# A change to a kernel

A Trainium2 kernel in raw Bass. Each change is traced through the code before it is run; then its result is given, and at the end why.

## The inputs

From the reference program:

~~~python
kernel_name = 'mk_gps_d4_gnn_r32_71f0c4'
~~~

The reference program's inputs, by name, type and shape:

~~~text
x: float32 [625, 512]
src: int32 [10000]
dst: int32 [10000]
edge_attr_8: float32 [10000, 8]
L0_gnn_Wl0: float32 [512, 512]
L0_gnn_bl0: float32 [512]
L0_gnn_Wr0: float32 [512, 512]
L0_gnn_g0: float32 [512]
L0_gnn_b0: float32 [512]
L0_gnn_Wl1: float32 [512, 512]
L0_gnn_bl1: float32 [512]
L0_gnn_Wr1: float32 [512, 512]
L0_gnn_g1: float32 [512]
L0_gnn_b1: float32 [512]
L0_gnn_Wl2: float32 [512, 512]
L0_gnn_bl2: float32 [512]
L0_gnn_Wr2: float32 [512, 512]
L0_gnn_g2: float32 [512]
L0_gnn_b2: float32 [512]
L0_gnn_a_prelu: float32 [1]
L0_mix_w_qkv: float32 [1536, 512]
L0_mix_w_out: float32 [512, 512]
L0_mix_b_out: float32 [512]
L0_ffn_Wr0: float32 [512, 4]
L0_ffn_W1_0: float32 [4, 512, 64]
L0_ffn_b1_0: float32 [4, 64]
L0_ffn_W2_0: float32 [4, 64, 512]
L0_ffn_b2_0: float32 [4, 512]
L0_ffn_Wr1: float32 [512, 8]
L0_ffn_W1_1: float32 [8, 512, 64]
L0_ffn_b1_1: float32 [8, 64]
L0_ffn_W2_1: float32 [8, 64, 512]
L0_ffn_b2_1: float32 [8, 512]
L1_gnn_W_self1: float32 [512, 512]
L1_gnn_W_neigh1: float32 [512, 512]
L1_gnn_b1: float32 [512]
L1_gnn_W_self2: float32 [512, 512]
L1_gnn_W_neigh2: float32 [512, 512]
L1_gnn_b2: float32 [512]
L1_mix_W_in: float32 [512, 512]
L1_mix_b_in: float32 [512]
L1_mix_Wq: float32 [64, 32]
L1_mix_Wk: float32 [64, 32]
L1_mix_Wv: float32 [64, 64]
L1_mix_W_out: float32 [512, 512]
L1_mix_b_out: float32 [512]
L1_ffn_W_f: float32 [1024, 512]
L1_ffn_b_f: float32 [512]
L1_ffn_W_i: float32 [1024, 512]
L1_ffn_b_i: float32 [512]
L1_ffn_W_c: float32 [1024, 512]
L1_ffn_b_c: float32 [512]
L1_ffn_W_o: float32 [1024, 512]
L1_ffn_b_o: float32 [512]
L2_gnn_Wq: float32 [512, 512]
L2_gnn_bq: float32 [512]
L2_gnn_Wk: float32 [512, 512]
L2_gnn_bk: float32 [512]
L2_gnn_Wv: float32 [512, 512]
L2_gnn_bv: float32 [512]
L2_gnn_Wo: float32 [512, 512]
L2_gnn_bo: float32 [512]
L2_mix_w_qkv: float32 [512, 1536]
L2_mix_w_proj: float32 [512, 512]
L2_mix_b_proj: float32 [512]
L2_ffn_gate_w: float32 [8, 512]
L2_ffn_w1: float32 [8, 512, 128]
L2_ffn_b1: float32 [8, 128]
L2_ffn_w2: float32 [8, 128, 512]
L2_ffn_b2: float32 [8, 512]
L2_ffn_sw1: float32 [512, 512]
L2_ffn_sb1: float32 [512]
L2_ffn_sw2: float32 [512, 512]
L2_ffn_sb2: float32 [512]
L3_gnn_W1: float32 [512, 256]
L3_gnn_b1: float32 [256]
L3_gnn_W2: float32 [256, 512]
L3_gnn_b2: float32 [512]
L3_gnn_Wg: float32 [512, 256]
L3_gnn_att_src: float32 [2, 128]
L3_gnn_att_dst: float32 [2, 128]
L3_gnn_bias_g: float32 [256]
L3_gnn_W3: float32 [256, 512]
L3_gnn_b3: float32 [512]
L3_mix_Wq: float32 [512, 512]
L3_mix_bq: float32 [512]
L3_mix_Wk: float32 [512, 512]
L3_mix_bk: float32 [512]
L3_mix_Wv: float32 [512, 512]
L3_mix_bv: float32 [512]
L3_mix_Wo: float32 [512, 512]
L3_mix_bo: float32 [512]
L3_mix_gamma: float32 [512]
L3_mix_beta: float32 [512]
L3_ffn_router_w: float32 [512, 8]
L3_ffn_router_b: float32 [8]
L3_ffn_Wi: float32 [8, 512, 2048]
L3_ffn_Wh: float32 [8, 512, 2048]
L3_ffn_b: float32 [8, 2048]
L3_ffn_Wo: float32 [8, 512, 512]
L3_ffn_bo: float32 [8, 512]
~~~

## The kernel

This version passes the check below. Parts that the changes do not touch are left out, as marked.

~~~python
from contextlib import ExitStack
import concourse.bass as bass
from concourse import mybir
F32 = mybir.dt.float32
BF16 = mybir.dt.bfloat16
F16 = mybir.dt.float16
I32 = mybir.dt.int32
U32 = mybir.dt.uint32
ALU = mybir.AluOpType
ACT = mybir.ActivationFunctionType
AX_X = mybir.AxisListType.X
LAST = 8
DONE = {1: "L0.done", 2: "F1.y", 3: "L1.done", 4: "L1f.hs", 5: "L2.done", 6: "L2f.eo1", 7: "L3.done", 8: "L3f.y7"}
N = 625
NT = 5
R = N // NT
D = 512
KC = D // 128
E = 10000
ET = 80
EP = E // ET
H = 8
BIG = 1.0e30
RING = 4
LS_FILL = 8
SLOTS = 4
ROWS = {
# ... lines 28 to 37 left out
ROW_HALVES = sorted(ROWS)
NROWS = max(len(x) for x in ROWS.values())
EBIAS = {2: ["L0_ffn_b2_0", "L0_ffn_b2_1"], 6: ["L2_ffn_b2"], 8: ["L3_ffn_bo"]}
COLS = [("L1_mix_b_in", 4), ("L1_ffn_b_f", 4), ("L1_ffn_b_i", 4), ("L1_ffn_b_o", 4), ("L1_ffn_b_c", 4),
# ... lines 42 to 47 left out
NCOLS = _n
WEIGHTS = [
# ... lines 50 to 81 left out
TILES = [
# ... lines 83 to 118 left out
MADE = [
# ... lines 120 to 143 left out
def kind_of(name):
    return name.split(".")[1].rstrip("0123456789")
def network(nc, io, last):
# ... lines 147 to 156 left out
    for name, k, half in MADE:
# ... lines 158 to 164 left out
    with ExitStack() as ctx:
        def sb(name, shape, dt=F32):
            return ctx.enter_context(nc.sbuf_tensor(name, shape, dt))
        def sem(name):
            return ctx.enter_context(nc.semaphore(name))
        PS = ctx.enter_context(nc.psum_tensor("PS", [128, SLOTS, 1024], F32))
        PSF = PS[:, :, :].rearrange("p s n -> p (s n)")
        ring = sb("ring", [128, RING, 2048])
        BUF = sb("BUF", [128, 10 * 2560])
        X = sb("X", [128, NT, D])
        AC = sb("AC", [128, NT, N])
        AH = sb("AH", [128, NT, N])
# ... lines 177 to 193 left out
        nw = sb("nw", [128, 4, NT])
        nwi = sb("nwi", [128, NT], I32)
        sm = sb("sm", [128, 12, NT, 8])
        smr = sb("smr", [128, 6, NT, 8])
        den = sb("den", [128, NT, 8])
        small = sb("small", [128, 64])
        ls_parts = sb("ls_parts", [128, KC, 32], BF16)
        ls_act = sb("ls_act", [128, 16])
        ls_gate = sb("ls_gate", [128, 20])
        ls_pr = sb("ls_pr", [128, 8])
        ls_2c = sb("ls_2c", [128, 4])
        ls_th = sb("ls_th", [128, 4])
        ls_rest = sb("ls_rest", [128, 4])
        ls_h2 = sb("ls_h2", [128, 4])
        def B(n, count=1):
            return BUF[:, n * 2560:(n + count) * 2560]
        def rowsof(ap, w=D):
            return ap[0:R, 0:NT * w].rearrange("p (t f) -> p t f", t=NT)
        def colsof(ap, k=KC):
            return ap[:, 0:k * N].rearrange("p (c n) -> p c n", c=k)
# ... lines 214 to 223 left out
        out_done = sem("out_done")
        dve_step = sem("dve_step")
        act_step = sem("act_step")
        pool_step = sem("pool_step")
        l1_hot = sem("l1_hot")
        l1_used = sem("l1_used")
        ls_full = sem("ls_full")
        ls_pre = sem("ls_pre")
        ls_sig = sem("ls_sig")
        ls_cell = sem("ls_cell")
        ls_tanh = sem("ls_tanh")
        ls_h = sem("ls_h")
        ls_part = sem("ls_part")
        rk_hot = sem("rk_hot")
        rk_seen = sem("rk_seen")
        rk_cum = sem("rk_cum")
        rk_pos = sem("rk_pos")
        rk_put = sem("rk_put")
        attr_in = sem("attr_in")
# ... lines 243 to 257 left out
        sorted_d = nc.dram_tensor("sorted_edges", (E + 1, 10), F32).ap()
        q_d = nc.dram_tensor("q_nodes", (N, D), F32).ap()
        k_d = nc.dram_tensor("k_nodes", (N, D), F32).ap()
        v_d = nc.dram_tensor("v_nodes", (N, D), F32).ap()
        block = ctx.enter_context(nc.Block())
        def full(stage, i):
            return tile_full, first[stage][0] + i + 1
        def evacd(stage, i=None):
            g0, k = first[stage]
            who, n = evac_at[g0 + (k - 1 if i is None else i)]
            return evac[who], n
        def made(name, n=None):
            kind = kind_of(name)
            k = [m[1] for m in MADE if m[0] == name][0]
            return made_sem[kind], made_at[name] + (k if n is None else n)
        def slot(stage, i):
            return PS[:, (first[stage][0] + i) % SLOTS, :]
        def bank(stage, i):
            return slot(stage, i)[:, 0:512]
        def half_done(half):
            return evacd(DONE[half]) if DONE[half] in first else made(DONE[half])
        def rows_ready(half):
            return rows_in, 16 * (ROW_HALVES.index(half) + 1)
        def ebias_ready(half):
            return ebias_in, 16 * (sorted(EBIAS).index(half) + 1)
        emitted = {}
        def make(ins, name):
            emitted[name] = emitted.get(name, 0) + 1
            ins.then_inc(made_sem[kind_of(name)], 1)
        def took(ins, stage, i):
            emitted[stage] = emitted.get(stage, 0) + 1
            assert emitted[stage] == i + 1
            ins.then_inc(evac[evac_at[first[stage][0] + i][0]], 1)
        def weight(name):
            n = weight_at[name]
            _, k, w, _ = weights[n]
            return ring[:, n % RING, 0:k * w].rearrange("p (k w) -> p k w", k=k)
        def weight_ready(name):
            n = weight_at[name]
            return weight_in[n % RING], 16 * (n // RING + 1)
        class Steps:
            def __init__(self, eng, s):
                self.eng, self.sem, self.n = eng, s, 0
            def done(self, ins):
                self.n += 1
                ins.then_inc(self.sem, 1)
                return self.n
            def after(self, n=None):
                self.eng.wait_ge(self.sem, self.n if n is None else n)
# ... lines 307 to 348 left out
        og = rowsof(B(5), 256)
        sd = sb("sd", [128, 4, NT])
        mxc = sb("mxc", [128, 2, NT])
        lx = AH[:, :, :].rearrange("p a b -> p (a b)")[:, 0:KC * N].rearrange("p (c n) -> p c n", c=KC)
        ls_out = colsof(B(0))
        ls_w = BUF[:, 2560:2560 + 12288].bitcast(BF16).rearrange("p (s j c n) -> p s j c n", s=3, j=4, c=KC)
        ls_turn = BUF[:, 2560 + 12288:2560 + 12800]
        ls_gx = BUF[:, 6 * 2560:6 * 2560 + 16 * N].rearrange("p (g n) -> p g n", g=16)
        ls_sum = PS[:, 0, 0:512]
        @block.sync
        def _(sp):
            with nc.allow_non_contiguous_dma("layouts"):
                sp.dma_start(src_i[0:EP, :, :], io["edges"]).then_inc(edges_in, 16)
                sp.dma_start(X[0:R, :, :], io["x"].rearrange("(t p) f -> p t f", p=R)).then_inc(x_in, 16)
                sp.dma_start(cols[:, :], io["cols"]).then_inc(consts_in, 16)
                sp.dma_start(wr[:, :, :, :], io["routers"]).then_inc(consts_in, 16)
                for n, (name, k, w, user) in enumerate(weights):
                    if n >= RING:
                        old = weights[n - RING][3]
                        if old.startswith("split"):
                            sp.wait_ge(*made("L1f.split", int(old[5:]) + 1))
                        else:
                            sp.wait_ge(*full(old, first[old][1] - 1))
                    sp.dma_start(ring[:, n % RING, 0:k * w].rearrange("p (k w) -> p k w", k=k),
                                 io[name]).then_inc(weight_in[n % RING], 16)
            sp.wait_ge(*half_done(last))
            sp.dma_start(io["out"].rearrange("(t p) f -> p t f", p=R), X[0:R, :, :]).then_inc(out_done, 16)
            sp.wait_ge(out_done, 16)
        @block.gpsimd
        def _(pool):
# ... lines 379 to 392 left out
            def mins(layer):
                tq, tk = colsof(tmpB), rowsof(tmpB)
                for c in range(KC):
                    pool.wait_ge(*evacd(layer + ".q", c))
                    make(nc.gpsimd.tensor_scalar(tq[:, c, :], qT[:, c, :], 0.0, None, ALU.min), layer + ".qmin")
                pool.wait_ge(*made(layer + ".qfm"))
                for t in range(NT):
                    pool.wait_ge(*evacd(layer + ".k", t))
                    make(nc.gpsimd.tensor_scalar(tk[:, t, :], kR[:, t, :], 0.0, None, ALU.min), layer + ".kmin")
            def load_rows(half):
                if half > 1:
                    pool.wait_ge(*half_done(half - 1))
                k = len(ROWS[half]) * D
                j = ROW_HALVES.index(half)
                pool.dma_start(rows[:, :, :].rearrange("p a b -> p (a b)")[:, 0:k],
                               io["rows"][j:j + 1, 0:k].to_broadcast([128, k])).then_inc(rows_in, 16)
                if half in EBIAS:
                    j = sorted(EBIAS).index(half)
                    pool.dma_start(eb[:, :, :], io["ebias"][j]).then_inc(ebias_in, 16)
# ... lines 412 to 428 left out
            if last >= 4:
# ... lines 430 to 435 left out
                st.done(nc.gpsimd.affine_select(out=tri, in_=tri, compare_op=ALU.is_gt, fill=0.0, base=0,
                                                pattern=[[1, EP]], channel_multiplier=-1))
                pool.wait_ge(*evacd("L1f.gx3"))
                pool.dma_start(attr[0:EP, :], io["attr"]).then_inc(attr_in, 16)
                st.after()
# ... lines 441 to 452 left out
                def scatter(it, u):
                    rk.tensor_copy(idx_stage[0:EP, u:u + 1], place[0:EP, bass.ds(it * 2 + u, 1)]).then_inc(staged, 1)
                    rk.tensor_copy(row_stage[0:EP, u, :], table[0:EP, bass.ds(it * 2 + u, 1), :]).then_inc(staged, 1)
                    pool.wait_ge(staged, it * 4 + (2 * u + 2))
                    pool.sem_inc(sent, 1)
                    pool.indirect_dma_start(sorted_d, bass.IndirectOffsetOnAxis(ap=idx_stage[0:EP, u:u + 1], axis=0),
                                            row_stage[0:EP, u, :], None).then_inc(scattered[u], 16)
# ... lines 460 to 465 left out
            if last >= 5:
# ... lines 467 to 480 left out
                def gather_qk(it, u):
                    for j in range(2):
                        rk.tensor_copy(idx_stage[0:EP, 2 * u + j:2 * u + j + 1],
                                       eidx[0:EP, j, bass.ds(it * 4 + u, 1)]).then_inc(qk_staged, 1)
                    pool.wait_ge(qk_staged, it * 8 + (2 * u + 2))
                    pool.sem_inc(sent, 1)
                    for j, (to, of) in enumerate(((gat_q, q_d), (gat_k, k_d))):
                        pool.indirect_dma_start(to[u], None, of, bass.IndirectOffsetOnAxis(
                            ap=idx_stage[0:EP, 2 * u + j:2 * u + j + 1], axis=0)).then_inc(qk_in[u], 16)
# ... lines 490 to 496 left out
                def gather_v(it, u):
                    rk.tensor_copy(idx_stage[0:EP, 2 * u:2 * u + 1],
                                   eidx[0:EP, 1, bass.ds(it * 2 + u, 1)]).then_inc(v_staged, 1)
                    pool.wait_ge(v_staged, it * 2 + (u + 1))
                    pool.sem_inc(sent, 1)
                    pool.indirect_dma_start(gat_v[u], None, v_d, bass.IndirectOffsetOnAxis(
                        ap=idx_stage[0:EP, 2 * u:2 * u + 1], axis=0)).then_inc(v_in[u], 16)
# ... lines 504 to 521 left out
        def _(pe):
            def begin(stage, i):
                g = first[stage][0] + i
                if g >= SLOTS:
                    who, n = evac_at[g - SLOTS]
                    pe.wait_ge(evac[who], n)
                return slot(stage, i)
            def mm_all(out, terms, stop_inc=True):
                for j, (a, b) in enumerate(terms):
                    ins = nc.tensor.matmul(out, a, b, start=(j == 0), stop=(j == len(terms) - 1))
                return ins
            def rows_stage(stage, terms, w=D):
                for t in range(NT):
                    o = begin(stage, t)
                    mm_all(o[0:R, 0:w], terms(t)).then_inc(tile_full, 1)
            def halves_stage(stage, c, terms, parts=128):
                o = begin(stage, c)
                for a, b in ((0, 512), (512, N)):
                    ins = mm_all(o[0:parts, a:b], terms(a, b))
                ins.then_inc(tile_full, 1)
            def dense_rows(stage, pairs, k=KC, w=D, extra=None):
                rows_stage(stage, lambda t: [(a[:, c, t * R:(t + 1) * R], b[:, c, 0:w]) for a, b in pairs
                                             for c in range(k)] + (extra(t) if extra else []), w)
            def dense_cols(stage, a, b, outs, k=KC):
                for o in range(outs):
                    halves_stage(stage, o, lambda lo, hi: [(b[:, c, 128 * o:128 * o + 128], a[:, c, lo:hi])
                                                           for c in range(k)])
            def turn_rows(stage, a, ready, k=KC):
                for t in range(NT):
                    o = begin(stage, t)
                    ready(t)
                    for c in range(k):
                        ins = nc.tensor.transpose(o[:, c * R:(c + 1) * R], a[:, t, 128 * c:128 * c + 128],
                                                  ident[0:R, 0:R])
                    ins.then_inc(tile_full, 1)
            def aggregate(stage, h):
                for c in range(KC):
                    halves_stage(stage, c, lambda lo, hi: [(h[:, t, 128 * c:128 * c + 128], AH[0:R, t, lo:hi])
                                                           for t in range(NT)])
# ... lines 561 to 589 left out
            def pieces():
                for s in range(NT):
                    a = 0
                    while a < N:
                        c = s * N + a
                        b = min(N, a + 512 - c % 512)
                        yield s, a, b, c
                        a = b
# ... lines 598 to 615 left out
            def conv(L, i, h, ht):
                aggregate(f"{L}.agg{i}", h)
                pe.wait_ge(*weight_ready(f"L0_gnn_Wl{i}"))
                pe.wait_ge(*weight_ready(f"L0_gnn_Wr{i}"))
                pe.wait_ge(*evacd(f"{L}.agg{i}"))
                dense_rows(f"{L}.conv{i}", [(agT, weight(f"L0_gnn_Wl{i}")), (ht, weight(f"L0_gnn_Wr{i}"))])
            def qkv(L):
                pe.wait_ge(*weight_ready(L + "_wq"))
                dense_cols(L + ".q", xnT, weight(L + "_wq"), KC)
                pe.wait_ge(*weight_ready(L + "_wk"))
                dense_rows(L + ".k", [(xnT, weight(L + "_wk"))])
                pe.wait_ge(*weight_ready(L + "_wv"))
                dense_rows(L + ".v", [(xnT, weight(L + "_wv"))])
            def att_out(L):
                turn_rows(L + ".oT", oR, lambda t: pe.wait_ge(*evacd(L + ".num", t)))
                pe.wait_ge(*evacd(L + ".oT"))
                pe.wait_ge(*weight_ready(L + "_wo"))
                dense_rows(L + ".out", [(oT, weight(L + "_wo"))])
# ... lines 634 to 645 left out
            def router(stage, a, which, n):
                o = begin(stage, 0)
                for t in range(NT):
                    ins = mm_all(o[0:R, n * t:n * t + n], [(a[:, c, t * R:(t + 1) * R], wr[:, which, c, 0:n])
                                                          for c in range(KC)])
                ins.then_inc(tile_full, 1)
            def turn_probs(stage, a, n):
                o = begin(stage, 0)
                for t in range(NT):
                    ins = nc.tensor.transpose(o[0:n, 128 * t:128 * t + R], a[0:R, t, 0:n], ident[0:R, 0:R])
                ins.then_inc(tile_full, 1)
# ... lines 657 to 746 left out
            if last >= 4:
                turn_rows("L1f.xnT", xn, lambda t: pe.wait_ge(*made("L1f.xn", t + 1)))
                o = begin("sort.deg", 0)
                pe.wait_ge(*made("sort.srcdeg"))
# ... lines 751 to 753 left out
                ins.then_inc(tile_full, 1)
                pe.wait_ge(*evacd("L1f.xnT"))
                for j, gname in enumerate("ifoc"):
                    pe.wait_ge(*weight_ready("L1_wx_" + gname))
                    dense_cols(f"L1f.gx{j}", lx, weight("L1_wx_" + gname), KC)
                pe.wait_ge(*evacd("L1f.gx3"))
                pe.wait_ge(*made("L1f.split"))
                pe.wait_ge(*made("sort.offs"))
                pe.wait_ge(*made("sort.consts"))
                pe.wait_ge(*evacd("sort.deg"))
                pe.sem_inc(rk_cum, 1)
                def step(t):
                    pe.wait_ge(ls_h, t * 3 + 3)
                    for c in range(KC):
                        for s in range(3):
                            for j in range(4):
                                ins = nc.tensor.matmul(ls_sum[32 * j:32 * j + 32, :], ls_parts[:, c, :],
                                                       ls_w[:, s, j, c, :], start=(c == 0 and s == 0),
                                                       stop=(c == KC - 1 and s == 2))
                    ins.then_inc(ls_full, 1)
                def fill(k):
                    for _ in range(k):
                        nc.tensor.matmul(PS[:, 3, 0:512], ls_w[:, 0, 0, 0, 0:128], ls_w[:, 0, 0, 0, :],
                                         start=True, stop=True)
                def rank(it, u):
                    pe.wait_ge(rk_hot, it * 2 + (u + 1))
                    pe.wait_ge(rk_seen, it * 2 + (u + 1))
                    pe.wait_ge(rk_pos, it * 2 + (u + 1))
                    for a, b in ((0, 512), (512, N)):
                        ins = mm_all(PS[0:EP, 1 + u, a:b], [(row0, offs_hi[:, a:b]), (row0, offs_lo[:, a:b]),
                                                            (oneb, seen[u][:, a:b]), (tri, hot_rank[u][:, a:b])])
                    ins.then_inc(rk_cum, 1)
                with pe.Fori(0, ET // 2) as it:
                    for u in range(2):
                        step(it * 2 + u)
                        rank(it, u)
                        fill(LS_FILL - 4)
                with pe.Fori(ET, N) as t:
                    step(t)
                    fill(LS_FILL)
                pe.wait_ge(ls_h, 3 * N + 3)
                for t in range(NT):
                    o = begin("L1f.hs", t)
                    for c in range(KC):
                        ins = nc.tensor.transpose(o[0:R, 128 * c:128 * c + 128], ls_out[:, c, t * R:(t + 1) * R],
                                                  ident[:, :])
                    ins.then_inc(tile_full, 1)
# ... lines 801 to 896 left out
                def spread(stage, j, column):
                    o = begin(stage, j)
                    for t in range(NT):
                        ins = nc.tensor.matmul(o[0:R, 128 * t:128 * t + R], column(t).to_broadcast([R, R]),
                                               ident[0:R, 0:R], start=True, stop=True)
                    ins.then_inc(tile_full, 1)
# ... lines 903 to 946 left out
        def _(act):
            st = Steps(act, act_step)
            def copy_rows(stage, dst, w=D, n=NT):
                for t in range(n):
                    act.wait_ge(*full(stage, t))
                    took(nc.scalar.activation(dst(t), bank(stage, t)[0:R, 0:w], ACT.Copy), stage, t)
            def copy_turned(stage, dst, k=KC):
                for t in range(NT):
                    act.wait_ge(*full(stage, t))
                    took(nc.scalar.activation(dst[:, :, t * R:(t + 1) * R],
                                              bank(stage, t)[:, 0:k * R].rearrange("p (c n) -> p c n", c=k),
                                              ACT.Copy), stage, t)
            def copy_cols(stage, dst, n, func=ACT.Copy, scale=1.0, bias=None):
                for c in range(n):
                    act.wait_ge(*full(stage, c))
                    kw = {"bias": bias(c)} if bias else {}
                    took(nc.scalar.activation(dst(c), slot(stage, c)[:, 0:N], func, scale=scale, **kw), stage, c)
            def exps(L):
                tq, tk = colsof(tmpB), rowsof(tmpB)
                for c in range(KC):
                    act.wait_ge(*made(L + ".qmin", c + 1))
                    make(nc.scalar.activation(tq[:, c, :], tq[:, c, :], ACT.Exp), L + ".qexp")
                for t in range(NT):
                    act.wait_ge(*made(L + ".kmin", t + 1))
                    make(nc.scalar.activation(tk[:, t, :], tk[:, t, :], ACT.Exp), L + ".kexp")
            hT, agT = colsof(B(3)), colsof(B(4))
# ... lines 973 to 983 left out
            def copy_probs(stage, n):
                act.wait_ge(*full(stage, 0))
                took(nc.scalar.activation(combT[0:n, :].rearrange("e (t p) -> e t p", t=NT),
                                          slot(stage, 0)[0:n, 0:640].rearrange("e (t p) -> e t p", t=NT)[:, :, 0:R],
                                          ACT.Copy), stage, 0)
            def exp_small(L, n):
                act.wait_ge(*made(L + ".sub"))
                make(nc.scalar.activation(sm[0:R, 1, :, 0:n], sm[0:R, 1, :, 0:n], ACT.Exp), L + ".pexp")
            if last >= 2:
# ... lines 993 to 1001 left out
            if last >= 3:
                copy_turned("L1.xnT", xnT)
                copy_cols("L1.agg0", lambda c: agT[:, c, :], KC)
                act.wait_ge(consts_in, 2 * 16)
                cb = COL_AT["L1_mix_b_in"]
                copy_cols("L1.xm", lambda c: colsof(B(6))[:, c, :], KC, ACT.Identity,
# ... lines 1008 to 1010 left out
                for t in range(NT):
                    act.wait_ge(*evacd("L1.mq", t))
                    make(nc.scalar.activation(mqR[:, t, :], mqR[:, t, :], ACT.Exp), "L1.pexp")
                copy_cols("L1.mk", lambda c: mkT[:, c, :], 2)
                copy_rows("L1.mv", lambda t: rowsof(B(9))[:, t, :])
                act.wait_ge(*made("L1.kneg"))
                for c in range(2):
                    make(nc.scalar.activation(mkT[:, c, :], mkT[:, c, :], ACT.Exp, bias=small[:, 12 + c:13 + c],
# ... lines 1019 to 1024 left out
                copy_turned("L1.oT", colsof(B(9)))
            if last >= 4:
                copy_turned("L1f.xnT", lx)
                act.wait_ge(*made("L1f.halfbias"))
                for j, gname in enumerate("ifoc"):
                    cb = COL_AT["L1_ffn_b_" + gname]
                    copy_cols(f"L1f.gx{j}", lambda c: ls_gx[:, 4 * j + c, :], KC, ACT.Identity,
                              scale=1.0 if gname == "c" else 0.5, bias=lambda c: cols[:, cb + c:cb + c + 1])
                with act.Fori(0, N) as t:
                    act.wait_ge(ls_pre, t + 1)
                    nc.scalar.activation(ls_gate[:, 0:16], ls_act[:, :], ACT.Tanh).then_inc(ls_sig, 1)
                    act.wait_ge(ls_cell, t * 2 + 2)
                    nc.scalar.activation(ls_th[:, :], ls_2c[:, :], ACT.Tanh, scale=0.5).then_inc(ls_tanh, 1)
            if last >= 5:
                copy_turned("L2.xnT", xnT)
                copy_cols("L2.q", lambda c: qT[:, c, :], KC)
                copy_rows("L2.k", lambda t: kR[:, t, :])
                copy_rows("L2.v", lambda t: vR[:, t, :])
                exps("L2")
                copy_turned("L2.oT", oT)
                act.wait_ge(*evacd("L2.out"))
                for j in range(20):
                    act.wait_ge(*full("L2.lT", j))
                    took(nc.scalar.activation(lrow.rearrange("h (p t) -> h t p", t=ET)[:, 4 * j:4 * j + 4, :],
                                              bank("L2.lT", j)[0:8, 0:500].rearrange("h (q p) -> h q p", q=4),
                                              ACT.Copy), "L2.lT", j)
                act.wait_ge(*evacd("L2.mR"))
                make(nc.scalar.activation(logit[0:EP, :, :], logit[0:EP, :, :], ACT.Exp), "L2.pexp")
                copy_turned("L2.yT", colsof(B(4)))
            def col(name, c):
                return cols[:, COL_AT[name] + c:COL_AT[name] + c + 1]
# ... lines 1056 to 1063 left out
            if last >= 7:
# ... lines 1065 to 1067 left out
                for t in range(NT):
                    act.wait_ge(*full("L3.xp", t))
                    took(nc.scalar.activation(xp[:, t, :, 0:128], bank("L3.xp", t)[0:R, 0:256].rearrange(
                        "p (h f) -> p h f", h=2), ACT.Copy), "L3.xp", t)
                def copy_spread(stage, n, dst):
                    for j in range(n):
                        act.wait_ge(*full(stage, j))
                        took(nc.scalar.activation(dst(j).rearrange("p (t n) -> p t n", t=NT),
                                                  slot(stage, j)[0:R, 0:640].rearrange("p (t n) -> p t n", t=NT)[:, :, 0:R],
                                                  ACT.Copy), stage, j)
                copy_spread("L3.sdB", 4, lambda j: sB[:, j, :])
                copy_spread("L3.mxB", 2, lambda j: mB[:, j, :])
                for j in range(10):
                    act.wait_ge(*made("L3.sub", j + 1))
                    make(nc.scalar.activation(pT[:, j, :], pT[:, j, :], ACT.Exp), "L3.pexp")
                copy_turned("L3.gT", colsof(B(3), 2), 2)
# ... lines 1084 to 1086 left out
            if last >= 8:
# ... lines 1088 to 1090 left out
                for e in range(8):
                    if e:
                        act.wait_ge(*made(f"L3f.hid{e - 1}"))
                    for b, x, at, func in ((2, "i", 0, ACT.Sigmoid), (3, "g", 8, ACT.Tanh), (4, "o", 12, ACT.Sigmoid)):
                        copy_cols(f"L3f.{x}{e}", lambda c: colsof(B(b))[:, c, :], KC, func,
                                  bias=lambda c: col("L3_ffn_b", 16 * e + at + c))
                    act.wait_ge(*made(f"L3f.cell{e}"))
                    make(nc.scalar.activation(colsof(B(2)), colsof(B(2)), ACT.Tanh), f"L3f.tc{e}")
        @block.vector
        def _(dve):
            st = Steps(dve, dve_step)
            V = nc.vector
            def row(name, w=D):
                for names in ROWS.values():
                    if name in names:
                        return rows[0:R, names.index(name), 0:w]
# ... lines 1107 to 1122 left out
            def normalize(src, put):
                for t in range(NT):
                    st.done(V.bn_stats(stats[0:R, t, :], src[:, t, :]))
                st.after()
                for t in range(NT):
                    st.done(V.bn_aggr(mv[0:R, t, :], stats[0:R, t, :]))
                st.after()
                st.done(V.tensor_scalar(nw[0:R, 0, :], mv[0:R, :, 1], 1e-5, None, ALU.add))
                st.after()
                y = rsqrt()
                for t in range(NT):
                    put(t, mv[0:R, t, 0:1], y[:, t:t + 1])
            Xr = X[0:R, :, :]
            def norm_x(stage, dst=None):
                d = xn if dst is None else dst
                normalize(Xr, lambda t, m, r: make(V.tensor_scalar(d[:, t, :], Xr[:, t, :], m, r, ALU.subtract, ALU.mult),
                                                   stage + ".xn"))
# ... lines 1140 to 1146 left out
            def one_hot(it, u):
                V.tensor_scalar(hot[0:EP, 2 * u * 1024:2 * u * 1024 + N], iota[0:EP, :],
                                ids[0:EP, 0, bass.ds(it * 2 + u, 1)], None, ALU.is_equal)
                V.tensor_scalar(hot[0:EP, (2 * u + 1) * 1024:(2 * u + 1) * 1024 + N], iota[0:EP, :],
                                ids[0:EP, 1, bass.ds(it * 2 + u, 1)], None, ALU.is_equal).then_inc(l1_hot, 1)
            for u in range(2):
                one_hot(0, u)
# ... lines 1154 to 1174 left out
            def feature_maps(L):
                tq, tk = colsof(tmpB), rowsof(tmpB)
                for c in range(KC):
                    dve.wait_ge(*made(L + ".qexp", c + 1))
                    make(V.scalar_tensor_tensor(qT[:, c, :], qT[:, c, :], 0.0, tq[:, c, :], ALU.max, ALU.add), L + ".qfm")
                for t in range(NT):
                    dve.wait_ge(*made(L + ".kexp", t + 1))
                    make(V.scalar_tensor_tensor(kR[:, t, :], kR[:, t, :], 0.0, tk[:, t, :], ALU.max, ALU.add), L + ".kfm")
# ... lines 1183 to 1194 left out
                def put(t, m, r):
                    st.done(V.tensor_scalar(u5[:, t, :], u5[:, t, :], m, r, ALU.subtract, ALU.mult))
# ... lines 1197 to 1265 left out
            def bc(ap, n):
                return ap.unsqueeze(2).to_broadcast([R, NT, n])
# ... lines 1268 to 1305 left out
            def over_sum(L, dst, src, n, tiny=0.0):
                st.done(V.reduce_sum(smr[0:R, 2, :, 0], src, AX_X))
                st.after()
                if tiny:
                    st.done(V.tensor_scalar(smr[0:R, 2, :, 0], smr[0:R, 2, :, 0], tiny, None, ALU.add))
                    st.after()
                st.done(V.reciprocal(smr[0:R, 3, :, 0], smr[0:R, 2, :, 0]))
                st.after()
                make(V.tensor_tensor(dst, src, bc(smr[0:R, 3, :, 0], n), ALU.mult), L + ".prob") if L else \
                    st.done(V.tensor_tensor(dst, src, bc(smr[0:R, 3, :, 0], n), ALU.mult))
            def level(lv, n):
                L = f"F{lv}"
# ... lines 1318 to 1391 left out
            if last >= 4:
# ... lines 1393 to 1410 left out
                                st.done(ins)
                        st.after()
                        if s < 2:
                            for q in range(4):
                                st.done(V.tensor_tensor(quarter[q], quarter[q], part[s][q], ALU.subtract))
                            st.after()
                V.memset(ls_gate[:, 16:20], 0.0).then_inc(ls_cell, 1)
                V.memset(ls_parts[:, :, :], 0.0).then_inc(ls_h, 3)
                dve.wait_ge(*full("sort.deg", 0))
                took(V.tensor_copy(cnt_src.rearrange("p (t n) -> p t n", t=NT),
                                   slot("sort.deg", 0)[0:R, 0:640].rearrange("p (t n) -> p t n", t=NT)[:, :, 0:R]), "sort.deg", 0)
                dve.wait_ge(*evacd("sort.deg"))
                st.done(V.memset(zeros, 0.0))
                st.after()
# ... lines 1425 to 1436 left out
                def rank_hot(it, u):
                    V.tensor_scalar(hot_rank[u], iota[0:EP, :], ids[0:EP, 0, bass.ds(it * 2 + u, 1)], None,
                                    ALU.is_equal).then_inc(rk_hot, 1)
                def rank_place(it, u):
                    dve.wait_ge(rk_hot, it * 2 + (u + 1))
                    dve.wait_ge(rk_cum, it * 2 + (u + 2))
                    dve.wait_ge(rk_pos, it * 2 + (u + 2))
                    V.tensor_tensor_reduce(out=junk[u], in0=hot_rank[u], in1=PS[0:EP, 1 + u, 0:N], scale=1.0, scalar=0.0,
                                           op0=ALU.mult, op1=ALU.add, accum_out=small[0:EP, 42 + u:43 + u]).then_inc(rk_pos, 1)
                    dve.wait_ge(rk_pos, it * 2 + (u + 3))
                    V.tensor_copy(place_f[0:EP, bass.ds(it * 2 + u, 1)], small[0:EP, 42 + u:43 + u]).then_inc(rk_put, 1)
                def step(t):
                    dve.wait_ge(ls_full, t + 1)
                    V.transpose(ls_turn, ls_sum).then_inc(ls_part, 1)
                    dve.wait_ge(ls_part, t * 6 + 1)
                    V.reduce_sum(ls_act[:, :], ls_turn.rearrange("p (g s) -> p g s", s=32)[:, :, 0:3],
                                 AX_X).then_inc(ls_part, 1)
                    dve.wait_ge(ls_part, t * 6 + 2)
                    V.tensor_tensor(ls_act[:, :], ls_act[:, :], ls_gx[:, :, bass.ds(t, 1)].rearrange("p g o -> p (g o)"),
                                    ALU.add).then_inc(ls_pre, 1)
                    dve.wait_ge(ls_cell, t * 2 + 1)
                    dve.wait_ge(ls_sig, t + 1)
                    V.scalar_tensor_tensor(ls_pr[:, :], ls_gate[:, 0:8], 1.0, ls_gate[:, 12:20],
                                           ALU.add, ALU.mult).then_inc(ls_part, 1)
                    dve.wait_ge(ls_part, t * 6 + 3)
                    V.tensor_tensor(ls_2c[:, :], ls_pr[:, 0:4], ls_pr[:, 4:8], ALU.add).then_inc(ls_cell, 1)
                    dve.wait_ge(ls_cell, t * 2 + 2)
                    V.tensor_scalar(ls_gate[:, 16:20], ls_2c[:, :], 0.5, None, ALU.mult).then_inc(ls_cell, 1)
                    out_t = ls_out[:, :, bass.ds(t, 1)].rearrange("p c o -> p (c o)")
                    dve.wait_ge(ls_tanh, t + 1)
                    V.scalar_tensor_tensor(ls_parts[:, :, 0], ls_gate[:, 8:12], 1.0, ls_th[:, :],
                                           ALU.add, ALU.mult).then_inc(ls_h, 1)
                    V.scalar_tensor_tensor(ls_h2[:, :], ls_gate[:, 8:12], 1.0, ls_th[:, :],
                                           ALU.add, ALU.mult).then_inc(ls_part, 1)
                    dve.wait_ge(ls_h, t * 3 + 4)
                    dve.wait_ge(ls_part, t * 6 + 4)
                    V.tensor_tensor(ls_parts[:, :, 1], ls_h2[:, :], ls_parts[:, :, 0], ALU.subtract).then_inc(ls_h, 1)
                    V.tensor_tensor(ls_rest[:, :], ls_h2[:, :], ls_parts[:, :, 0], ALU.subtract).then_inc(ls_part, 1)
                    dve.wait_ge(ls_h, t * 3 + 5)
                    dve.wait_ge(ls_part, t * 6 + 5)
                    V.tensor_tensor(ls_parts[:, :, 2], ls_rest[:, :], ls_parts[:, :, 1], ALU.subtract).then_inc(ls_h, 1)
                    V.tensor_copy(out_t, ls_h2[:, :]).then_inc(ls_part, 1)
                dve.wait_ge(*evacd("L1f.gx3"))
                for u in range(2):
                    rank_hot(0, u)
                    step(u)
                    rank_place(0, u)
                with dve.Fori(1, ET // 2) as it:
                    for u in range(2):
                        dve.wait_ge(rk_seen, it * 2 + u)
# ... lines 1487 to 1492 left out
                make(V.tensor_scalar(place[0:EP, :], place_f[0:EP, :], 1.0, None, ALU.add), "sort.place")
                st.done(V.tensor_copy(table[0:EP, :, 0:2], ids[0:EP, :, :].rearrange("p j t -> p t j")))
                st.after()
                make(V.tensor_copy(table[0:EP, :, 2:10], attr[0:EP, :].rearrange("p (t c) -> p t c", c=8)), "sort.table")
                with dve.Fori(ET, N) as t:
                    step(t)
                dve.wait_ge(ls_part, 6 * N)
                for t in range(NT):
                    dve.wait_ge(*full("L1f.hs", t))
                    took(V.scalar_tensor_tensor(Xr[:, t, :], bank("L1f.hs", t)[0:R, :], 0.5, Xr[:, t, :],
                                                ALU.mult, ALU.add), "L1f.hs", t)
                dve.wait_ge(*evacd("L1f.hs"))
            if last >= 5:
                norm_x("L2")
# ... lines 1507 to 1521 left out
                with dve.Fori(0, ET // 4) as it:
                    for u in range(4):
# ... lines 1524 to 1526 left out
                        V.reduce_sum(logit[0:EP, bass.ds(it * 4 + u, 1), :].rearrange("p o h -> p (o h)"),
                                     prod.rearrange("p (h d) -> p h d", h=H), AX_X).then_inc(qk_prod, 1)
                        dve.wait_ge(qk_prod, it * 4 + (u + 1))
                make(V.scalar_tensor_tensor(logit[0:EP, :, :], logit[0:EP, :, :], 0.125, sorted_e[0:EP, 1:ET + 1, 2:10],
# ... lines 1531 to 1550 left out
                def weigh(it, u):
                    p = logit[0:EP, bass.ds(it * 2 + u, 1), :].rearrange("p o h -> p (o h)")
                    V.tensor_scalar(hot_s[u], iota[0:EP, :], sorted_e[0:EP, bass.ds(it * 2 + (u + 1), 1), 0], None,
                                    ALU.is_equal).then_inc(pv_ready, 1)
                    V.tensor_copy(pv[u][:, 512:520], p).then_inc(pv_ready, 1)
                    dve.wait_ge(v_in[u], it * 16 + 16)
                    V.tensor_tensor(pv[u][:, 0:512].rearrange("p (h d) -> p h d", h=H),
                                    gat_v[u].rearrange("p (h d) -> p h d", h=H),
                                    p.unsqueeze(2).to_broadcast([EP, H, 64]), ALU.mult).then_inc(pv_ready, 1)
                    dve.wait_ge(pv_ready, it * 6 + (3 * u + 3))
                    V.memset(small[0:1, 40 + u:41 + u], 0.0).then_inc(v_used, 1)
# ... lines 1562 to 1682 left out
                def put3(t, m, r):
                    st.done(V.tensor_scalar(u5[:, t, :], u5[:, t, :], m, r, ALU.subtract, ALU.mult))
# ... lines 1685 to 1709 left out
                def add_expert(e):
                    before = "L3f.b" if e == 0 else f"L3f.y{e - 1}"
                    for t in range(NT):
                        dve.wait_ge(*full(f"L3f.y{e}", t))
                        dve.wait_ge(*evacd(before, t))
                        took(V.scalar_tensor_tensor(Xr[:, t, :], bank(f"L3f.y{e}", t)[0:R, :], comb[:, t, e:e + 1],
                                                    Xr[:, t, :], ALU.mult, ALU.add), f"L3f.y{e}", t)
# ... lines 1717 to 1729 left out
def kernel(**inputs):
# ... lines 1731 to 1734 left out
    def chunked(w):
        k = w.shape[0] // 128
        return np.ascontiguousarray(w.reshape(k, 128, w.shape[1]).transpose(1, 0, 2))
# ... lines 1738 to 1773 left out
    for n, half in enumerate(ROW_HALVES):
# ... lines 1775 to 1790 left out
    for n, half in enumerate(sorted(EBIAS)):
# ... lines 1792 to 1799 left out
    for name, v in arrays.items():
        v = np.ascontiguousarray(v)
        fed["in_" + name] = v
        io[name] = nc.dram_tensor("in_" + name, v.shape, mybir.dt.from_np(v.dtype), kind="ExternalInput").ap()
    io["out"] = nc.dram_tensor("result", (N, D), F32, kind="ExternalOutput").ap()
# ... lines 1805 to 1808 left out
~~~

## The check

Each version is built for the chip and then run in the instruction-level simulator with its race detector on. The run must end, and the outputs must be finite and agree with the reference within bounds. A version can fail by a data race, a semaphore race, a deadlock, NaN or inf, wrong values, a read of memory that it has not written, or a refusal by the build. The simulator fills memory that was never written with NaN and refuses most reads of bytes that still belong to an earlier tile. The race detector takes semaphore waits and drains, with what follows from them, as order. Queue order serves between TensorE's matmuls and transposes, except in the row-tile case below; on another engine it does not order a compute instruction's write after an earlier compute instruction's read, whatever the distance. It also counts as data races, when nothing orders them, two engines on one PSUM bank and 32-partition quadrant, reads included; two matmuls from different row tiles of one tiling mode into one bank and quadrant; and two Pool instructions in which different Q7 cores both read or both write the same 16 partitions, the cores being counted from each operand's start partition. A wait on an engine's compute instruction covers its earlier compute instructions. Most reads of SBUF or PSUM bytes last written under another tensor's name are refused, padding included.

## Change 1, to the kernel above

~~~diff
--- before.py
+++ after.py
@@ -197,14 +197,12 @@
         smr = sb("smr", [128, 6, NT, 8])
         den = sb("den", [128, NT, 8])
         small = sb("small", [128, 64])
-        ls_parts = sb("ls_parts", [128, KC, 32], BF16)
-        ls_act = sb("ls_act", [128, 16])
-        ls_gate = sb("ls_gate", [128, 20])
-        ls_pr = sb("ls_pr", [128, 8])
-        ls_2c = sb("ls_2c", [128, 4])
-        ls_th = sb("ls_th", [128, 4])
-        ls_rest = sb("ls_rest", [128, 4])
-        ls_h2 = sb("ls_h2", [128, 4])
+        ls_parts = sb("ls_parts", [128, KC, 4])
+        ls_act = sb("ls_act", [128, 2, 8])
+        ls_gate = sb("ls_gate", [128, 2, 10])
+        ls_pr = sb("ls_pr", [128, 2, 4])
+        ls_th = sb("ls_th", [128, 2, 2])
+        ls_turn = sb("ls_turn", [128, 16, 33])
         def B(n, count=1):
             return BUF[:, n * 2560:(n + count) * 2560]
         def rowsof(ap, w=D):
@@ -227,13 +225,18 @@
         pool_step = sem("pool_step")
         l1_hot = sem("l1_hot")
         l1_used = sem("l1_used")
-        ls_full = sem("ls_full")
-        ls_pre = sem("ls_pre")
-        ls_sig = sem("ls_sig")
-        ls_cell = sem("ls_cell")
-        ls_tanh = sem("ls_tanh")
-        ls_h = sem("ls_h")
-        ls_part = sem("ls_part")
+        ls_full = [sem(f"ls_full{f}") for f in range(2)]
+        ls_turned = [sem(f"ls_turned{f}") for f in range(2)]
+        ls_pre = [sem(f"ls_pre{f}") for f in range(2)]
+        ls_sig = [sem(f"ls_sig{f}") for f in range(2)]
+        ls_prod = [sem(f"ls_prod{f}") for f in range(2)]
+        ls_cell = [sem(f"ls_cell{f}") for f in range(2)]
+        ls_tanh = [sem(f"ls_tanh{f}") for f in range(2)]
+        ls_high = [sem(f"ls_high{f}") for f in range(2)]
+        ls_mid = [sem(f"ls_mid{f}") for f in range(2)]
+        ls_h = [sem(f"ls_h{f}") for f in range(2)]
+        ls_gxin = sem("ls_gxin")
+        ls_kept = sem("ls_kept")
         rk_hot = sem("rk_hot")
         rk_seen = sem("rk_seen")
         rk_cum = sem("rk_cum")
@@ -352,9 +355,10 @@
         lx = AH[:, :, :].rearrange("p a b -> p (a b)")[:, 0:KC * N].rearrange("p (c n) -> p c n", c=KC)
         ls_out = colsof(B(0))
         ls_w = BUF[:, 2560:2560 + 12288].bitcast(BF16).rearrange("p (s j c n) -> p s j c n", s=3, j=4, c=KC)
-        ls_turn = BUF[:, 2560 + 12288:2560 + 12800]
         ls_gx = BUF[:, 6 * 2560:6 * 2560 + 16 * N].rearrange("p (g n) -> p g n", g=16)
-        ls_sum = PS[:, 0, 0:512]
+        ls_half = ls_w.rearrange("p s q c (j f n) -> p s q c j f n", j=4, f=2)
+        ls_sum = [PS[:, 0, 512 * f:512 * f + 256] for f in range(2)]
+        ls_cut = ls_parts[:, :, :].bitcast(BF16)
         @block.sync
         def _(sp):
             with nc.allow_non_contiguous_dma("layouts"):
@@ -762,15 +766,22 @@
                 pe.wait_ge(*made("sort.consts"))
                 pe.wait_ge(*evacd("sort.deg"))
                 pe.sem_inc(rk_cum, 1)
+                pe.wait_ge(ls_h[1], 1)
                 def step(t):
-                    pe.wait_ge(ls_h, t * 3 + 3)
-                    for c in range(KC):
-                        for s in range(3):
-                            for j in range(4):
-                                ins = nc.tensor.matmul(ls_sum[32 * j:32 * j + 32, :], ls_parts[:, c, :],
-                                                       ls_w[:, s, j, c, :], start=(c == 0 and s == 0),
-                                                       stop=(c == KC - 1 and s == 2))
-                    ins.then_inc(ls_full, 1)
+                    def half(f, chunks):
+                        for c in chunks:
+                            for s in range(3):
+                                for q in range(4):
+                                    ins = nc.tensor.matmul(ls_sum[f][32 * q:32 * q + 3, :].rearrange("p (j n) -> p j n", j=4),
+                                                           ls_cut[:, c, 1:6:2], ls_half[:, s, q, c, :, f, :],
+                                                           start=(c == 0 and s == 0), stop=(c == KC - 1 and s == 2))
+                        return ins
+                    pe.wait_ge(ls_h[0], t + 1)
+                    half(0, (0, 1))
+                    half(1, (0, 1))
+                    pe.wait_ge(ls_h[1], t + 1)
+                    half(0, (2, 3)).then_inc(ls_full[0], 1)
+                    half(1, (2, 3)).then_inc(ls_full[1], 1)
                 def fill(k):
                     for _ in range(k):
                         nc.tensor.matmul(PS[:, 3, 0:512], ls_w[:, 0, 0, 0, 0:128], ls_w[:, 0, 0, 0, :],
@@ -791,7 +802,7 @@
                 with pe.Fori(ET, N) as t:
                     step(t)
                     fill(LS_FILL)
-                pe.wait_ge(ls_h, 3 * N + 3)
+                pe.wait_ge(ls_kept, N + 1)
                 for t in range(NT):
                     o = begin("L1f.hs", t)
                     for c in range(KC):
@@ -1028,13 +1039,36 @@
                 act.wait_ge(*made("L1f.halfbias"))
                 for j, gname in enumerate("ifoc"):
                     cb = COL_AT["L1_ffn_b_" + gname]
-                    copy_cols(f"L1f.gx{j}", lambda c: ls_gx[:, 4 * j + c, :], KC, ACT.Identity,
+                    copy_cols(f"L1f.gx{j}", lambda c: ls_gx[:, 8 * (c // 2) + 2 * j + c % 2, :], KC, ACT.Identity,
                               scale=1.0 if gname == "c" else 0.5, bias=lambda c: cols[:, cb + c:cb + c + 1])
-                with act.Fori(0, N) as t:
-                    act.wait_ge(ls_pre, t + 1)
-                    nc.scalar.activation(ls_gate[:, 0:16], ls_act[:, :], ACT.Tanh).then_inc(ls_sig, 1)
-                    act.wait_ge(ls_cell, t * 2 + 2)
-                    nc.scalar.activation(ls_th[:, :], ls_2c[:, :], ACT.Tanh, scale=0.5).then_inc(ls_tanh, 1)
+                def put_gx(t):
+                    nc.scalar.activation(ls_turn[:, :, 0], ls_gx[:, :, bass.ds(t, 1)].rearrange("p g o -> p (g o)"),
+                                         ACT.Copy).then_inc(ls_gxin, 1)
+                def gates(f, t):
+                    act.wait_ge(ls_pre[f], t + 1)
+                    nc.scalar.activation(ls_gate[:, f, 0:8], ls_act[:, f, :], ACT.Tanh).then_inc(ls_sig[f], 1)
+                def cell(f, t):
+                    act.wait_ge(ls_cell[f], t + 2)
+                    nc.scalar.activation(ls_th[:, f, :], ls_gate[:, f, 8:10], ACT.Tanh, scale=0.5).then_inc(ls_tanh[f], 1)
+                def keep(t):
+                    act.wait_ge(ls_high[1], t + 1)
+                    nc.scalar.activation(ls_out[:, :, bass.ds(t, 1)].rearrange("p c o -> p (c o)"), ls_parts[:, :, 0],
+                                         ACT.Copy).then_inc(ls_kept, 1)
+                act.wait_ge(*evacd("L1f.gx3"))
+                act.wait_ge(ls_cell[1], 1)
+                put_gx(0)
+                with act.Fori(0, N - 1) as t:
+                    gates(0, t)
+                    cell(0, t)
+                    gates(1, t)
+                    put_gx(t + 1)
+                    cell(1, t)
+                    keep(t)
+                gates(0, N - 1)
+                cell(0, N - 1)
+                gates(1, N - 1)
+                cell(1, N - 1)
+                keep(N - 1)
             if last >= 5:
                 copy_turned("L2.xnT", xnT)
                 copy_cols("L2.q", lambda c: qT[:, c, :], KC)
@@ -1414,8 +1448,9 @@
                             for q in range(4):
                                 st.done(V.tensor_tensor(quarter[q], quarter[q], part[s][q], ALU.subtract))
                             st.after()
-                V.memset(ls_gate[:, 16:20], 0.0).then_inc(ls_cell, 1)
-                V.memset(ls_parts[:, :, :], 0.0).then_inc(ls_h, 3)
+                V.memset(ls_gate[:, :, :], 0.0).then_inc(ls_cell[0], 1)
+                V.memset(ls_turn[:, :, :], 0.0).then_inc(ls_cell[1], 1)
+                V.memset(ls_parts[:, :, :], 0.0).then_inc(ls_kept, 1)
                 dve.wait_ge(*full("sort.deg", 0))
                 took(V.tensor_copy(cnt_src.rearrange("p (t n) -> p t n", t=NT),
                                    slot("sort.deg", 0)[0:R, 0:640].rearrange("p (t n) -> p t n", t=NT)[:, :, 0:R]), "sort.deg", 0)
@@ -1445,38 +1480,45 @@
                                            op0=ALU.mult, op1=ALU.add, accum_out=small[0:EP, 42 + u:43 + u]).then_inc(rk_pos, 1)
                     dve.wait_ge(rk_pos, it * 2 + (u + 3))
                     V.tensor_copy(place_f[0:EP, bass.ds(it * 2 + u, 1)], small[0:EP, 42 + u:43 + u]).then_inc(rk_put, 1)
+                def turn(f, t):
+                    dve.wait_ge(ls_full[f], t + 1)
+                    V.transpose(ls_turn[:, 8 * f:8 * f + 8, 1:33], ls_sum[f].rearrange("p (g n) -> p g n", g=8)
+                                ).then_inc(ls_turned[f], 1)
+                def gather(f, t):
+                    dve.wait_ge(ls_turned[f], t + 1)
+                    V.reduce_sum(ls_act[:, f, :], ls_turn[:, 8 * f:8 * f + 8, 0:4], AX_X).then_inc(ls_pre[f], 1)
+                def state(f, t):
+                    dve.wait_ge(ls_sig[f], t + 1)
+                    V.scalar_tensor_tensor(ls_pr[:, f, :], ls_gate[:, f, 0:4], 1.0, ls_gate[:, f, 6:10],
+                                           ALU.add, ALU.mult).then_inc(ls_prod[f], 1)
+                    dve.wait_ge(ls_prod[f], t + 1)
+                    V.scalar_tensor_tensor(ls_gate[:, f, 8:10], ls_pr[:, f, 2:4], 0.5, ls_pr[:, f, 0:2],
+                                           ALU.mult, ALU.add).then_inc(ls_cell[f], 1)
+                def hidden(f, t):
+                    k = slice(2 * f, 2 * f + 2)
+                    dve.wait_ge(ls_tanh[f], t + 1)
+                    if f == 0:
+                        dve.wait_ge(ls_kept, t + 1)
+                    V.scalar_tensor_tensor(ls_parts[:, k, 0], ls_gate[:, f, 4:6], 1.0, ls_th[:, f, :],
+                                           ALU.add, ALU.mult).then_inc(ls_high[f], 1)
+                    dve.wait_ge(ls_high[f], t + 1)
+                    V.tensor_tensor(ls_parts[:, k, 1], ls_parts[:, k, 0], ls_cut[:, k, 1], ALU.subtract).then_inc(ls_mid[f], 1)
+                    dve.wait_ge(ls_mid[f], t + 1)
+                    V.tensor_tensor(ls_parts[:, k, 2], ls_parts[:, k, 1], ls_cut[:, k, 3], ALU.subtract).then_inc(ls_h[f], 1)
                 def step(t):
-                    dve.wait_ge(ls_full, t + 1)
-                    V.transpose(ls_turn, ls_sum).then_inc(ls_part, 1)
-                    dve.wait_ge(ls_part, t * 6 + 1)
-                    V.reduce_sum(ls_act[:, :], ls_turn.rearrange("p (g s) -> p g s", s=32)[:, :, 0:3],
-                                 AX_X).then_inc(ls_part, 1)
-                    dve.wait_ge(ls_part, t * 6 + 2)
-                    V.tensor_tensor(ls_act[:, :], ls_act[:, :], ls_gx[:, :, bass.ds(t, 1)].rearrange("p g o -> p (g o)"),
-                                    ALU.add).then_inc(ls_pre, 1)
-                    dve.wait_ge(ls_cell, t * 2 + 1)
-                    dve.wait_ge(ls_sig, t + 1)
-                    V.scalar_tensor_tensor(ls_pr[:, :], ls_gate[:, 0:8], 1.0, ls_gate[:, 12:20],
-                                           ALU.add, ALU.mult).then_inc(ls_part, 1)
-                    dve.wait_ge(ls_part, t * 6 + 3)
-                    V.tensor_tensor(ls_2c[:, :], ls_pr[:, 0:4], ls_pr[:, 4:8], ALU.add).then_inc(ls_cell, 1)
-                    dve.wait_ge(ls_cell, t * 2 + 2)
-                    V.tensor_scalar(ls_gate[:, 16:20], ls_2c[:, :], 0.5, None, ALU.mult).then_inc(ls_cell, 1)
-                    out_t = ls_out[:, :, bass.ds(t, 1)].rearrange("p c o -> p (c o)")
-                    dve.wait_ge(ls_tanh, t + 1)
-                    V.scalar_tensor_tensor(ls_parts[:, :, 0], ls_gate[:, 8:12], 1.0, ls_th[:, :],
-                                           ALU.add, ALU.mult).then_inc(ls_h, 1)
-                    V.scalar_tensor_tensor(ls_h2[:, :], ls_gate[:, 8:12], 1.0, ls_th[:, :],
-                                           ALU.add, ALU.mult).then_inc(ls_part, 1)
-                    dve.wait_ge(ls_h, t * 3 + 4)
-                    dve.wait_ge(ls_part, t * 6 + 4)
-                    V.tensor_tensor(ls_parts[:, :, 1], ls_h2[:, :], ls_parts[:, :, 0], ALU.subtract).then_inc(ls_h, 1)
-                    V.tensor_tensor(ls_rest[:, :], ls_h2[:, :], ls_parts[:, :, 0], ALU.subtract).then_inc(ls_part, 1)
-                    dve.wait_ge(ls_h, t * 3 + 5)
-                    dve.wait_ge(ls_part, t * 6 + 5)
-                    V.tensor_tensor(ls_parts[:, :, 2], ls_rest[:, :], ls_parts[:, :, 1], ALU.subtract).then_inc(ls_h, 1)
-                    V.tensor_copy(out_t, ls_h2[:, :]).then_inc(ls_part, 1)
+                    dve.wait_ge(ls_gxin, t + 1)
+                    turn(0, t)
+                    gather(0, t)
+                    turn(1, t)
+                    state(0, t)
+                    gather(1, t)
+                    hidden(0, t)
+                    state(1, t)
+                    hidden(1, t)
                 dve.wait_ge(*evacd("L1f.gx3"))
+                dve.wait_ge(ls_kept, 1)
+                for f in range(2):
+                    V.memset(ls_sum[f], 0.0).then_inc(ls_h[f], 1)
                 for u in range(2):
                     rank_hot(0, u)
                     step(u)
@@ -1496,7 +1538,6 @@
                 make(V.tensor_copy(table[0:EP, :, 2:10], attr[0:EP, :].rearrange("p (t c) -> p t c", c=8)), "sort.table")
                 with dve.Fori(ET, N) as t:
                     step(t)
-                dve.wait_ge(ls_part, 6 * N)
                 for t in range(NT):
                     dve.wait_ge(*full("L1f.hs", t))
                     took(V.scalar_tensor_tensor(Xr[:, t, :], bank("L1f.hs", t)[0:R, :], 0.5, Xr[:, t, :],
~~~

### Trace

1. Hunks in order.
- Buffers: `ls_parts` becomes F32 [128, KC, 4]; `ls_act`, `ls_gate`, `ls_pr`, `ls_th` gain a half index; `ls_turn` becomes its own [128,16,33]; `ls_2c`, `ls_rest`, `ls_h2` go.
- Semaphores: 7 become 22, ten of them per half f.
- Views: `ls_half` on `ls_w`, `ls_sum[f]` at PS slot 0 columns 512f..512f+255, `ls_cut` as bf16 over `ls_parts`.
- PE: step in halves, M=3; final wait on `ls_kept`.
- ACT: gx order changed; `put_gx`, `gates`, `cell`, `keep`.
- DVE: memsets, the new step, `ls_sum` memset; the wait on `ls_part` at 6N goes.

2. Layout. `ls_w` has 24576 bf16 / (3·4·4) = 512 columns, so j=4, f=2 gives n=64. Old column 128·gate + 32·chunk + n becomes column 64·gate + 32·(chunk%2) + n of half chunk//2, which is group 2·gate + chunk%2. The gx copy goes to `8 * (c // 2) + 2 * j + c % 2`; gate o, chunk 3 gives 13, and half 1 group 5 is 8+5=13. They agree. The matmul output is [3,4,64] and rhs is [128,4,64].

3. Do the gates still mean the same? In `ls_act[f]`, i is 0:2, f 2:4, o 4:6, c 6:8; `ls_gate` 8:10 holds 2c. `ls_pr` = (gate[0:4]+1)·gate[6:10] gives 2ig and (1+tf)·2c; half the second plus the first is 2fc+2ig, the new 2c. Tanh has scale 0.5, and (1+to)·th is 2h, as before.

4. Split of h. Word w of `ls_parts` has its upper half at bf16 index 2w+1. Word 1 = word 0 − cut[1], word 2 = word 1 − cut[3]; the stationary operand `1:6:2` is indices 1, 3, 5. Truncation instead of rounding, three 8-bit pieces of a 24-bit mantissa. Each subtraction takes fp32 and bf16 SBUF inputs into fp32. Alignment: bf16 index 1 starts at byte 2, a multiple of its size, which the Trainium skill's SBUF page allows.

5. Are rows 32q+3 to 32q+31 of `ls_sum` defined? A matmul of M=3 writes three rows; the transpose reads all 128 partitions. `V.memset(ls_sum[f], 0.0)` writes all of them under PS, so the reads are of zeros, and `0:4` takes only gx and three rows.
Both transpose sides are [128,8,32]: block g moves row 32q+s, column 32g+n to partition 32q+n, slot 1+s of a 33-word group. The strided output is the one new form of that operand; nothing printed refuses it, and the Trainium skill does not say how the 3-D form is checked.

6. Accumulation. Half 0 is bank 0 and half 1 bank 1 of slot 0 (512 fp32 = 2 KiB). Per the Trainium skill's PSUM page a start clears bank × written quadrants; start is at c=0, s=0 for each q, one quadrant each. The open groups of the two halves are in different banks, so neither clears the other. All use the full 128 rows, so no second row tile appears.

7. Does the memset of banks 0 and 1 meet an earlier user? DVE waits `evacd("L1f.gx3")` and earlier `evacd("sort.deg")`; the gx tiles are evacuated in sequence by ACT. PE then waits `ls_h[1]` ≥ 1, the second memset, which covers the first. The `ls_parts` memset precedes through `ls_kept` ≥ 1. Ordered.

8. PE counts. t=0: `ls_h[0]` ≥ 1 and `ls_h[1]` ≥ 1, by memsets. t=1: ≥ 2, from the third instruction of `hidden(f,0)`. t=624: ≥ 625, one memset plus 624 hiddens. Chunks 0,1 need half 0 only; `hidden(0)` writes k=0:2. May PE at t=1 overwrite bank 1 while `turn(1,0)` reads? `turn(1,0)` precedes `hidden(0,0)` on DVE, whose semaphore PE waited. In the other direction, turns wait `ls_full[f]` ≥ t+1, on the last matmul of the half, and PE is then in another bank.
May DVE overwrite `ls_parts` under PE? `hidden(0,t)` comes after both `ls_full` waits. Closed.

9. `ls_turn`. `put_gx(0)` waits `ls_cell[1]` ≥ 1, the memset of `ls_turn`, which covers that of `ls_gate`. `put_gx(t+1)` follows ACT's wait on `ls_pre[1]` ≥ t+1, so gather(1,t) and gather(0,t) are done reading. DVE's step waits `ls_gxin` ≥ t+1 before `turn`, which also orders turn's write after the previous gathers. Last: `put_gx(624)` at t=623 gives 625, and step 624 waits 625. ACT's read of its own `ls_gx` is behind `evacd("L1f.gx3")`.

10. Gate and cell. `ls_cell[f]` is 1 after the memsets and t+2 after state t; `cell` waits t+2. State reads columns 8:10 of the last step: `ls_sig[f]` ≥ t+1 depends on gather t, behind state t−1 on DVE. The `ls_pr` rewrite is ordered likewise. ACT's write of 0:8 comes after `ls_pre[f]`, past hidden(·,t−1). `ls_act` rewrite: DVE waited `ls_sig[f]` ≥ t in state t−1. `ls_th` rewrite: ACT has waited `ls_cell` t+2, past hidden t−1. Column 8:10 rewrite versus ACT's tanh read: `ls_sig` t+1 comes after cell t−1 on ACT.

11. Could `keep` collide? keep(t) waits `ls_high[1]` ≥ t+1, which covers half 0's write. hidden(0,t) waits `ls_kept` ≥ t+1 (memset plus t keeps), so keep(t−1) has read; hidden(1,t) follows that wait on the same queue. Words 1 and 2 are not read by keep. Word 1's overwrite against last step's third instruction goes through `ls_tanh`, past gather t. Closed.

12. Cycle search. DVE: turn0, gather0, turn1, state0 (sig0), gather1, hidden0 (tanh0), state1 (sig1), hidden1 (tanh1). ACT: gates0, cell0, gates1, put_gx, cell1, keep. Each wait is met by an earlier item on the other queue; `put_gx` needs nothing new. `turn(1)` before `state(0)` needs only PE. No cycle.

13. Semaphore mix. Only `ls_kept` has two incrementing engines; the DVE memset is first and keep(0) follows DVE's own work through `ls_high[1]`, so `ls_kept` ≥ 1 has one source. The others have one engine each.

14. Tail. The removed `ls_part` wait guarded `ls_out`. PE now waits `ls_kept` ≥ 626 = N+1, behind every put_gx and keep on ACT and, through `ls_high[1]`, every turn. Slot 0 is safe for `L1f.hs`, and later BUF users follow that stage. `rank_place`'s reuse of `small` is still separated by the step's self-waits.

15. Space: `ls_turn` adds 2112 bytes, others shrink slightly; the total cannot be formed since lines 177 to 193 are left out. Fifteen more semaphores, against the 256 on the core, of which some are reserved.

16. Nothing found fails. The riskiest new access is the transpose into the 33-stride `ls_turn` beside ACT's column 0; `dve.wait_ge(ls_gxin, t + 1)` closes its ordering, and the operand form is the remaining doubt. A pass is forecast.

Verdict before the run: it passes the check (chance of passing: 82 in 100).

### Result

The version passed the check. It also gave the right result on a Trainium2 chip.

## Why change 1 passed

A near version read memory that it had not written, or went out of bounds:

~~~text
RuntimeError: Attempt to read data for psum tensor PS (id: 1) accessed memory that's partially uninitialized
~~~

From that version to this one:

~~~diff
--- before.py
+++ after.py
@@ -767,4 +767,5 @@
                 pe.wait_ge(*evacd("sort.deg"))
                 pe.sem_inc(rk_cum, 1)
+                pe.wait_ge(ls_h[1], 1)
                 def step(t):
                     def half(f, chunks):
@@ -802,5 +803,5 @@
                     step(t)
                     fill(LS_FILL)
-                pe.wait_ge(ls_kept, N)
+                pe.wait_ge(ls_kept, N + 1)
                 for t in range(NT):
                     o = begin("L1f.hs", t)
@@ -1055,4 +1056,5 @@
                                          ACT.Copy).then_inc(ls_kept, 1)
                 act.wait_ge(*evacd("L1f.gx3"))
+                act.wait_ge(ls_cell[1], 1)
                 put_gx(0)
                 with act.Fori(0, N - 1) as t:
@@ -1449,6 +1451,5 @@
                 V.memset(ls_gate[:, :, :], 0.0).then_inc(ls_cell[0], 1)
                 V.memset(ls_turn[:, :, :], 0.0).then_inc(ls_cell[1], 1)
-                V.memset(ls_parts[:, :, :], 0.0).then_inc(ls_h[0], 1)
-                V.memset(ls_act[:, :, :], 0.0).then_inc(ls_h[1], 1)
+                V.memset(ls_parts[:, :, :], 0.0).then_inc(ls_kept, 1)
                 dve.wait_ge(*full("sort.deg", 0))
                 took(V.tensor_copy(cnt_src.rearrange("p (t n) -> p t n", t=NT),
@@ -1497,4 +1498,6 @@
                     k = slice(2 * f, 2 * f + 2)
                     dve.wait_ge(ls_tanh[f], t + 1)
+                    if f == 0:
+                        dve.wait_ge(ls_kept, t + 1)
                     V.scalar_tensor_tensor(ls_parts[:, k, 0], ls_gate[:, f, 4:6], 1.0, ls_th[:, f, :],
                                            ALU.add, ALU.mult).then_inc(ls_high[f], 1)
@@ -1514,4 +1517,7 @@
                     hidden(1, t)
                 dve.wait_ge(*evacd("L1f.gx3"))
+                dve.wait_ge(ls_kept, 1)
+                for f in range(2):
+                    V.memset(ls_sum[f], 0.0).then_inc(ls_h[f], 1)
                 for u in range(2):
                     rank_hot(0, u)
~~~

The place most easily broken is the read of `ls_sum` by `V.transpose`. Each matmul now writes the three rows `ls_sum[f][32 * q:32 * q + 3, :]`, so the four values of `q` together write 12 of the 128 partitions that the transpose reads. The kernel before the change wrote `32 * j:32 * j + 32` from a stationary operand of 32 columns, so its matmuls covered all 128.

`V.memset(ls_sum[f], 0.0).then_inc(ls_h[f], 1)` fills the other 116 first, and `pe.wait_ge(ls_h[1], 1)` holds PE back until both fills are done. The near version has neither line; its `ls_h` increments came from memsets of `ls_parts` and `ls_act`. Its message names tensor `PS`, `partially uninitialized`, which fits this transpose. It does not name the half.

Half 1 is likely: the printed gx stages use `halves_stage`, whose last column is 624, while `ls_sum[1]` reaches 767. Stale written data in half 0 would not raise this message. The deciding rule, no read of unwritten memory, comes from the check and the message.

The added fill affects no result: the gather takes slots `0:4`, gx and three written rows. Order across steps rests on `ls_full`, `ls_h`, `ls_gxin`, `ls_kept`, `ls_pre`, `ls_sig`, `ls_cell` and `ls_tanh`, each traced to a wait. A chip run of the near version: not run.

The trace in hindsight. The forecast was right. Step 5 decided it: it saw that M=3 leaves rows 32q+3 to 32q+31 unwritten and named the memset that writes them; step 7 ordered that memset before PE. The recounts agree: 24576/48 = 512 columns, 22 semaphores, 2112 bytes for `ls_turn`, and a final wait of 626. The result settles the doubt of steps 5 and 16 about the strided transpose output, which builds and also runs correctly on the chip. Steps 7, 14 and 15 leaned partly on left-out lines, for earlier PSUM users, later BUF users and the space total.

To carry over. When a matmul's output is narrowed to fewer partitions, recount what the following full-width PSUM read covers, and find the ordered write that fills the remaining rows and columns, even if their values are discarded afterwards.
